# A change to a kernel

A Trainium2 kernel in raw Bass. Each change is traced through the code before it is run; then its result is given, and at the end why.

## The inputs

From the reference program:

~~~python
kernel_name = 'mk_xattn_seq_d1_seqx_r2_34e14f'
~~~

The reference program's inputs, by name, type and shape:

~~~text
x: float32 [8, 512, 1024]
ctx_2048: float32 [8, 512, 1024]
mask_BxS2_bf1: bool [8, 512]
L0_xattn_Wq: float32 [1024, 1024]
L0_xattn_Wk: float32 [1024, 1024]
L0_xattn_Wv: float32 [1024, 1024]
L0_xattn_Wo: float32 [1024, 1024]
L0_xattn_ln_gamma: float32 [1024]
L0_xattn_ln_beta: float32 [1024]
L0_xattn_gate: float32 [1]
~~~

## The kernel

This version passes the check below. Parts that the changes do not touch are left out, as marked.

~~~python
from contextlib import ExitStack
import numpy as np
import concourse.bass as bass
from concourse import mybir
F32 = mybir.dt.float32
F32R = mybir.dt.float32r
U8 = mybir.dt.uint8
ACT = mybir.ActivationFunctionType
ALU = mybir.AluOpType
P = 128
B, T, D = 8, 512, 1024
HD = 64
KT = D // P
PAIRS = D // P
TB = T // P
X_BY_V, A_BY_V = (), ()
FIRST_BY_V = range(KT // 2)
SCALE = HD ** -0.5
EPS = 1e-5
MASKED = -1.0e30
WQ, WK, WV, WO = range(4)
LAST = B * PAIRS - 1
FIRST_SPLITS = [(WQ, 0), (WK, 0), (WV, 0), (WQ, 1), (WK, 1)]
BODY_SPLITS = [[(WV, 1), (WQ, 2), (WK, 2)]]
BODY_SPLITS += [[(WV, k + 1), (WQ, k + 2), (WK, k + 2), (WO, k - 1)] for k in range(1, PAIRS - 2)]
BODY_SPLITS += [[(WV, PAIRS - 1), (WO, PAIRS - 1), (WO, PAIRS - 3)], [(WO, PAIRS - 2)]]
ORDER = FIRST_SPLITS + [one for some in BODY_SPLITS for one in some]
NUMBER = {one: m for m, one in enumerate(ORDER)}
SPLITS = len(ORDER)
CTX_LOADS = {1: (0, 1), 2: (2,), 3: (3,)}
ROW_STATS = {(2, 1): (0,), (3, 0): (1, 2), (3, 1): (3,), (4, 0): (4,), (4, 1): (5,), (5, 0): (6, 7)}
MOMENTS = {(4, 0): 0, (5, 0): 1}
NORM = {(4, 1): 0, (5, 0): 1, (5, 1): 2, (6, 0): 3}
MASK_BODY = 2
FILL = ((5, 4, 7, 2, 18), (5, 4, 9, 2, 16))
assert all(sum(f) == 3 * KT * 3 // 2 for f in FILL)
def xattn_kernel(nc, xT, ctx, mask, wts, gamma, beta, gate, yT, kept_hi, kept_lo, sums):
    es = ExitStack()
    with es:
        def sb(name, shape, dt=F32):
            return es.enter_context(nc.sbuf_tensor(name, shape, dt))
        def banks(name, n):
            return es.enter_context(nc.psum_tensor(name, [P, n, T], F32))
        def sem(name):
            return es.enter_context(nc.semaphore(name))
        xy = sb("xy", [P, 2, KT, T])
        cx = sb("cx", [P, TB, D])
        x_hi, x_lo = sb("x_hi", [P, KT, T], F32R), sb("x_lo", [P, KT, T], F32R)
        a_hi, a_lo = sb("a_hi", [P, KT, T], F32R), sb("a_lo", [P, KT, T], F32R)
        w_raw = sb("w_raw", [P, 2, D])
        w_hi, w_lo = sb("w_hi", [P, 4, D], F32R), sb("w_lo", [P, 4, D], F32R)
# ... lines 52 to 65 left out
        ident = sb("ident", [P, P])
        bn = sb("bn", [P, TB, 2, 6])
        mv = sb("mv", [P, TB, 2])
        nmean, vpe, rstd, nhalf = (sb(n, [P, TB]) for n in ("nmean", "vpe", "rstd", "nhalf"))
        gam, bet = sb("gam", [P, KT]), sb("bet", [P, KT])
        gate_in, tg = sb("gate_in", [P, 1]), sb("tg", [P, 1])
        sc = banks("sc", TB)
# ... lines 73 to 75 left out
        before_hi, before_lo, last_hi, last_lo = x_hi[:, 0], x_lo[:, 0], x_hi[:, 1], x_lo[:, 1]
        pj_both = banks("pj", 2)
        pj = [pj_both[:, 0], pj_both[:, 1]]
        const_ld, x_ld, mask_ld = sem("const_ld"), sem("x_ld"), sem("mask_ld")
        ctx_ld = [sem(f"ctx_ld{s}") for s in range(TB)]
        x_free, a_free = sem("x_free"), sem("a_free")
        x_first, ctx_first = ([sem(f"{n}_first{i}") for i in range(4)] for n in ("x", "ctx"))
        w_ld = [sem("w_ld0"), sem("w_ld1")]
        w_out = [sem(f"w_out{n}") for n in range(4)]
# ... lines 85 to 89 left out
        init_done, row_done, mask_done, mrow_done = sem("init_done"), sem("row_done"), sem("mask_done"), sem("mrow_done")
# ... lines 91 to 93 left out
        ql_done, kl_done, vl_done = sem("ql_done"), sem("kl_done"), sem("vl_done")
        oadd_done, acc_done = sem("oadd_done"), sem("acc_done")
        bn_done, stat_done, eps_done = sem("bn_done"), sem("stat_done"), sem("eps_done")
        xlv_done, alv_done = sem("xlv_done"), sem("alv_done")
        tg_done, exp_done, vt_done, vh_done = sem("tg_done"), sem("exp_done"), sem("vt_done"), sem("vh_done")
        qh_done, kh_done, ph_done = sem("qh_done"), sem("kh_done"), sem("ph_done")
        otmp_done, oh_done, whi_done = sem("otmp_done"), sem("oh_done"), sem("whi_done")
        xh_done, at_done, ah_done = sem("xh_done"), sem("at_done"), sem("ah_done")
        ident_done, nhalf_done, wlo_done = sem("ident_done"), sem("nhalf_done"), sem("wlo_done")
        pl_done, sum_done, om_done, ol_done = sem("pl_done"), sem("sum_done"), sem("om_done"), sem("ol_done")
        rstd_done, centre_done, z_done, xlp_done, alp_done = sem("rstd_done"), sem("centre_done"), sem("z_done"), sem("xlp_done"), sem("alp_done")
# ... lines 105 to 107 left out
        def f32(ap):
            return ap.bitcast(F32)
        def ge(eng, s, value):
            if not isinstance(value, int) or value > 0:
                eng.wait_ge(s, value)
        def at(i):
            return cx[:, :, i * P:(i + 1) * P]
        def blocks(ap):
            return ap.rearrange("p (s t) -> p s t", s=TB)
        halves = (slice(0, HD), slice(HD, P))
        groups = [slice(32 * g, 32 * (g + 1)) for g in range(4)]
        def splits(b, kind, pair):
            return isinstance(b, int) and b == 0 and (kind, pair) in NUMBER
        def low_of(b, i, mine):
            if isinstance(b, int) and b == -1:
                by_v = i in FIRST_BY_V
                return by_v, (i if by_v else i - len(FIRST_BY_V)) + 1
            by_v = i in mine
            same = [n for n in range(KT) if (n in mine) == by_v]
            return by_v, b * len(same) + (KT // 2 + same.index(i) + 1)
        def w_arrived(kind, pair):
            return pair * 32 - 32 * (PAIRS - (3 if kind == WO else 1))
        block = es.enter_context(nc.Block())
        def run_bodies(body, last_body):
            for k in range(LAST):
                b, j = divmod(k, PAIRS)
                kind = "switch" if j == PAIRS - 1 else "prepare" if j == PAIRS - 2 and b < B - 1 else "plain"
                body(k, b, j, kind)
            last_body(LAST)
        @block.sync
        def _(sp):
# ... lines 139 to 143 left out
            def load_raw(kind, pair):
                m = NUMBER[kind, pair]
                sp.wait_ge(wlo_done, m - 1)
                sp.dma_start(w_raw[:, m % 2], wts[kind][pair]).then_inc(w_ld[m % 2], 16)
                keep_w(m - 2)
# ... lines 149 to 161 left out
            def load_mask(b):
                sp.dma_start(mask_u8[:], mask[bass.ds(b, 1), :].to_broadcast((P, T))).then_inc(mask_ld, 16)
# ... lines 164 to 174 left out
                    sp.dma_start(r_four[32 * g:32 * (g + 1)],
                                 sums[:, g // 2].rearrange("(c j) b -> j c b", c=4)).then_inc(rx_done, 16)
            def load_ctx(b, i):
                sp.wait_ge(alv_done, b * len(A_BY_V) + KT // 2)
                sp.nop(nofuse=True)
                sp.wait_ge(alp_done, b * (KT - len(A_BY_V)) + KT // 2)
                sp.nop(nofuse=True)
                sp.dma_start(cx[:, i], ctx[bass.ds(b + 1, 1), i * P:(i + 1) * P].rearrange("a p d -> p (a d)")
                             ).then_inc(ctx_ld[i], 16)
# ... lines 184 to 255 left out
            def last_batch():
# ... lines 257 to 276 left out
                for count, n in enumerate((0, 2, 1, 3)):
                    sp.wait_ge(acc_done, 4 * LAST + count - (2 if n == 3 else 3))
                    sp.dma_start(yT[b, :, n * 2 * T:(n + 1) * 2 * T],
                                 xy[:, b % 2, 2 * n:2 * n + 2].rearrange("p k t -> p (k t)")).then_inc(y_st, 16)
                sp.wait_ge(y_st, 16 * (B - 1) + 16 * TB)
            sp.dma_start(w_raw[:, 0], wts[WQ][0]).then_inc(w_ld[0], 16)
            for s in range(TB):
                sp.dma_start(cx[:, s], ctx[0, s * P:(s + 1) * P]).then_inc(ctx_first[s], 16)
            sp.dma_start(gam[:], gamma).then_inc(const_ld, 16)
            sp.dma_start(bet[:], beta).then_inc(const_ld, 16)
            sp.dma_start(gate_in[:], gate.to_broadcast((P, 1))).then_inc(const_ld, 16)
            load_mask(0)
            for c in range(4):
                sp.dma_start(xy[:, 0, 2 * c:2 * c + 2].rearrange("p k t -> p (k t)"),
                             xT[0, :, c * 2 * T:(c + 1) * 2 * T]).then_inc(x_first[c], 16)
            sp.dma_start(w_raw[:, 1], wts[WK][0]).then_inc(w_ld[1], 16)
            for one in FIRST_SPLITS[2:]:
                load_raw(*one)
            first_batch()
# ... lines 296 to 298 left out
        @block.tensor
        def _(pe):
            def scores(k, h, kind):
                if h == 0:
                    pe.wait_ge(ql_done, k * 2 + 2)
                    pe.wait_ge(qh_done, k * 4 + 4)
                    pe.wait_ge(kl_done, k * 2 + 2)
                    pe.wait_ge(kh_done, k * 4 + 4)
                ge(pe, acc_done, k * 4 - (6 if h and kind != "last" else 8))
                for i in range(2):
                    ge(pe, sub_done, k * 4 + 2 * h + i - 1)
                    for s in (2 * i, 2 * i + 1):
                        cols = slice(s * P, (s + 1) * P)
                        pe.matmul(sc[:, s], kt[:, h, 0, cols], qt[:, h, 0], start=True, stop=False)
                        mm = pe.matmul(sc[:, s], kt[:, h, 1, cols], qt[:, h, 1], start=False, stop=True)
                    mm.then_inc(s_done, 1)
            def turn_v(k):
                pe.wait_ge(vt_done, k + 1)
                for s in range(TB):
                    mm = pe.transpose(pj[0][:, s * P:(s + 1) * P], vt[:, s * P:(s + 1) * P], ident[:])
                mm.then_inc(vtr_done, 1)
            def values(k, h, i):
                if i == 0:
# ... lines 322 to 356 left out
            def projections(k, b, kind):
                first = isinstance(k, int) and k == -1
                for w, dst, done, s_hi, s_lo in ((WQ, pj[1], q_done, x_hi, x_lo), (WK, pj[0], k_done, a_hi, a_lo),
                                                 (WV, pj[1], v_done, a_hi, a_lo)):
                    if isinstance(k, int) and (w, k + 1) in NUMBER:
                        pe.wait_ge(wlo_done, NUMBER[w, k + 1] + 1)
                    else:
                        pe.wait_ge(w_in[w], w_arrived(w, k + 1))
                    if w == WQ:
                        ge(pe, vt_done, k + 1)
                    elif w == WK:
                        ge(pe, vl_done, k + 1)
                    else:
                        pe.wait_ge(qh_done, k * 4 + 8)
                        pe.wait_ge(ql_done, k * 2 + 4)
                    for i in range(KT):
                        if kind == "switch" and w != WV:
                            by_v, count = low_of(b, i, X_BY_V if w == WQ else A_BY_V)
                            if w == WQ:
                                pe.wait_ge(xlv_done if by_v else xlp_done, count)
                            else:
                                pe.wait_ge(alv_done if by_v else alp_done, count)
                        cols = slice(i * P, (i + 1) * P)
                        pe.matmul(dst, w_hi[:, w, cols], s_hi[:, i], start=i == 0, stop=False)
                        yield
                        pe.matmul(dst, w_hi[:, w, cols], s_lo[:, i], start=False, stop=False)
                        yield
                        mm = pe.matmul(dst, w_lo[:, w, cols], s_hi[:, i], start=False, stop=i == KT - 1)
                        if i == KT - 1:
                            mm.then_inc(done, 1)
                        elif kind == "prepare" and w != WK:
                            mm.then_inc(x_free if w == WQ else a_free, 1)
                        yield
            def turn_ctx(k, b, i):
                if i == 0:
                    pe.wait_ge(z_done, b * TB + 2 * TB)
                if not (isinstance(k, int) and k == -1) and i in (0, 4):
                    pe.wait_ge(sub_done, k * 4 + (2 if i == 0 else 4))
                if i >= 2:
                    pe.wait_ge(at_done, b * KT + (KT + i - 1))
                for s in range(TB):
                    mm = pe.transpose(sc[:, 2 + i % 2, s * P:(s + 1) * P], cx[:, s, i * P:(i + 1) * P], ident[:])
                mm.then_inc(ct_done, 1)
            def take(stream, n):
                for _ in range(n):
                    next(stream, None)
            def body(k, b, j, kind):
                stream = projections(k, b, kind)
                for h in range(2):
                    f = FILL[h]
                    if kind == "switch" and h == 0:
                        pe.wait_ge(at_done, b * KT + 2 * KT)
                    if kind == "prepare" and h == 1:
                        pe.wait_ge(at_done, b * KT + (KT + 4))
                    if isinstance(k, int) and k == 0 and h == 0:
                        pe.wait_ge(mrow_done, 2)
                        pe.wait_ge(init_done, 5)
                    if j == 0 and h == 0 and not (isinstance(k, int) and k == 0):
                        pe.wait_ge(mrow_done, b * 2 + 2)
                    scores(k, h, kind)
                    take(stream, f[0])
                    before = (k, 0) if h else (k - 1, 1)
                    started = h or not (isinstance(k, int) and k == 0)
                    if started:
                        values(*before, 0)
                    late = f[2] if kind == "switch" and h else 0
                    take(stream, f[1] + late)
                    if started:
                        values(*before, 1)
                    if h == 0:
                        turn_v(k)
                    take(stream, f[2] - late)
                    out_step(k, h, 0, kind)
                    if kind == "prepare":
                        turn_ctx(k, b, 4 * h)
                        turn_ctx(k, b, 4 * h + 1)
                    take(stream, f[3] if kind != "prepare" else f[3] + 4)
                    out_step(k, h, 1, kind)
                    if kind == "prepare":
                        turn_ctx(k, b, 4 * h + 2)
                        turn_ctx(k, b, 4 * h + 3)
                    take(stream, f[4] if kind != "prepare" else f[4] - 4)
# ... lines 439 to 443 left out
            def before_pair(n, dst):
                for c in range(2):
                    out_block(LAST - 1, WV, 2 * n + c, dst[:, c], before_hi, before_lo, done=False,
                              wait=n == 0 and c == 0)
            def last_pair(n, dst):
                for c in range(2):
                    mm = out_block(LAST, WQ, 2 * n + c, dst[:, c], last_hi, last_lo, first=False,
                                   wait=n == 0 and c == 0)
                    if n == 3 or c == 1:
                        mm.then_inc(op_done, 1)
# ... lines 454 to 494 left out
                pe.wait_ge(acc_done, 4 * k - 3)
                before_pair(3, upper)
                last_pair(3, upper)
            stream = projections(-1, -1, "switch")
            pe.wait_ge(ident_done, 2)
            for i in range(KT):
                turn_ctx(-1, -1, i)
                take(stream, 3)
            take(stream, 6 * KT)
            pe.wait_ge(at_done, KT)
            run_bodies(body, last_body)
        @block.scalar
        def _(act):
            def split_w(b, kind, pair, slot=None):
                if not splits(b, kind, pair):
                    return
                m = NUMBER[kind, pair]
                slot = kind if slot is None else slot
                act.wait_ge(w_ld[m % 2], 16 * (m // 2 + 1))
                ge(act, w_out[slot], 32 * PAIRS if slot != kind else 32 * pair)
                act.copy(w_hi[:, slot], w_raw[:, m % 2]).then_inc(whi_done, 1)
            def gather_maxima(k, h):
                act.wait_ge(mo_done, k * 2 + h + 1)
                for c in range(1, 4):
                    act.copy(m_four[groups[0], c], m_four[groups[c], 0]).then_inc(mf_done, 1)
            def hand_out_maxima(k, h):
                act.wait_ge(ma_done, k * 2 + h + 1)
                for g in range(1, 4):
                    act.copy(m_all[groups[g]], m_all[groups[0]]).then_inc(mv_done, 1)
            def copy_vt(k):
                act.wait_ge(v_done, k + 1)
                ge(act, vtr_done, k)
                act.copy(vt[:], pj[1]).then_inc(vt_done, 1)
# ... lines 528 to 539 left out
            def q_high(k, h):
                act.wait_ge(q_done, k + 2)
                ge(act, s_done, k * 4 + 2 * h + 2)
                half, other = halves[h], halves[1 - h]
                act.copy(qt[half, h, 0], pj[1][half]).then_inc(qh_done, 1)
                act.copy(qt[other, h, 0], pj[1][half]).then_inc(qh_done, 1)
            def k_high(k, h):
                act.wait_ge(k_done, k + 2)
                ge(act, s_done, k * 4 + 4)
                half = halves[h]
                act.copy(kt[half, h, 0], pj[0][half]).then_inc(kh_done, 1)
                act.copy(kt[half, h, 1], pj[0][half]).then_inc(kh_done, 1)
            def o_move(k, h):
                act.wait_ge(pv_done, k * 4 + 2 * h + 2)
                ge(act, oadd_done, k * 2 + h - 1)
                act.copy(o_tmp[halves[h]], pv[h][halves[1 - h], 0]).then_inc(otmp_done, 1)
            def moments(b, pair):
                rows = slice(0, TB) if b < 0 else slice(2 * pair, 2 * pair + 2)
                act.wait_ge(bn_done, b * 3 * TB + (6 * TB if b < 0 or pair else 4 * TB + 3))
                act.activation(vpe[:, rows], mv[:, rows, 1], ACT.Identity, bias=eps[:]).then_inc(stat_done, 1)
                act.mul(nmean[:, rows], mv[:, rows, 0], -1.0).then_inc(stat_done, 1)
            def norm_quarter(b, s):
                act.wait_ge(stat_done, b * 4 + 4 + 2 * (s // 2))
                act.activation(cx[:, s], cx[:, s], ACT.Identity, bias=nmean[:, s:s + 1]).then_inc(centre_done, 1)
                act.wait_ge(rstd_done, b * 2 + 2 + s // 2)
                act.wait_ge(centre_done, b * TB + s + 1)
                act.mul(cx[:, s], cx[:, s], rstd[:, s:s + 1]).then_inc(z_done, 1)
            def mask_rows(k, b):
                act.wait_ge(mask_ld, b * 16 + 32)
                act.nop(nofuse=True)
                ge(act, s_done, k * 4 + 4)
                act.nop(nofuse=True)
                for h, row in ((0, HD), (1, 0)):
                    act.activation(kt[row:row + 1, h, 1], mask_u8[row:row + 1], ACT.Identity, bias=masked[row:row + 1],
                                   scale=-MASKED).then_inc(mrow_done, 1)
            def o_high(k, out=o_hi[:], src=r_b[:]):
                act.wait_ge(om_done, k + 1)
                if k < LAST - 1:
                    ge(act, op_done, k * 4)
                act.copy(out, src).then_inc(oh_done, 1)
            def x_high(k, b, i, parity):
                if isinstance(b, int) and b == -1:
                    act.wait_ge(x_first[i // 2], 16)
                else:
                    if i == 0:
                        act.wait_ge(x_ld, b * 64 + 64)
                    if i < KT - 1:
                        act.wait_ge(x_free, b * (KT - 1) + i + 1)
                    else:
                        act.wait_ge(q_done, k + 2)
                act.copy(x_hi[:, i], xy[:, bass.ds(parity, 1), i].rearrange("p a t -> p (a t)")).then_inc(xh_done, 1)
            def a_float(b, i):
                act.wait_ge(ct_done, b * KT + (KT + i + 1))
                act.activation(at(i), blocks(sc[:, 2 + i % 2]), ACT.Identity,
                               bias=bet[:, i:i + 1], scale=gam[:, i:i + 1]).then_inc(at_done, 1)
            def a_high(k, b, i):
                act.wait_ge(at_done, b * KT + (KT + i + 1))
                if i < KT - 1:
                    act.wait_ge(a_free, b * (KT - 1) + i + 1)
                else:
                    act.wait_ge(v_done, k + 1)
                act.copy(blocks(a_hi[:, i]), at(i)).then_inc(ah_done, 1)
            def body(k, b, j, kind):
                begun = not (isinstance(k, int) and k == 0)
                copy_vt(k)
                if not (isinstance(k, int) and k < 2):
                    o_high(k - 2)
                if (j, 0) in NORM and b < B - 1:
# ... lines 608 to 610 left out
                        a_high(k, b, i)
                gather_maxima(k, 0)
                hand_out_maxima(k, 0)
                if kind == "switch":
                    for i in range(KT // 2, KT):
                        a_high(k, b, i)
                split_w(b, WV, j + 1)
# ... lines 618 to 667 left out
            def last_body(k):
# ... lines 669 to 686 left out
                o_high(k, last_hi, last_r)
            act.wait_ge(w_ld[0], 16)
            act.copy(w_hi[:, WQ], w_raw[:, 0]).then_inc(whi_done, 1)
            act.wait_ge(eps_done, 1)
            moments(-1, 0)
            for i in range(KT):
                x_high(-1, -1, i, 0)
            act.wait_ge(const_ld, 48)
            act.activation(tg[:], gate_in[:], ACT.Tanh).then_inc(tg_done, 1)
            for i in range(KT):
                a_float(-1, i)
                if i == 1:
                    act.wait_ge(w_ld[1], 16)
                    act.copy(w_hi[:, WK], w_raw[:, 1]).then_inc(whi_done, 1)
            act.wait_ge(w_ld[0], 32)
            act.copy(w_hi[:, WV], w_raw[:, 0]).then_inc(whi_done, 1)
            act.wait_ge(init_done, 5)
            mask_rows(-1, -1)
            q_high(-1, 0)
            q_high(-1, 1)
            act.wait_ge(w_ld[1], 32)
            act.wait_ge(w_out[WQ], 32)
            act.copy(w_hi[:, WQ], w_raw[:, 1]).then_inc(whi_done, 1)
            k_high(-1, 0)
            k_high(-1, 1)
            act.wait_ge(w_ld[0], 48)
            act.wait_ge(w_out[WK], 32)
            act.copy(w_hi[:, WK], w_raw[:, 0]).then_inc(whi_done, 1)
            run_bodies(body, last_body)
        @block.vector
        def _(dve):
# ... lines 718 to 758 left out
            def q_low(k, h):
                dve.wait_ge(qh_done, k * 4 + 2 * h + 6)
                half = halves[h]
                dve.tensor_tensor(qt[half, h, 1], pj[1][half], f32(qt[half, h, 0]), ALU.subtract).then_inc(ql_done, 1)
            def k_low(k, h):
                dve.wait_ge(kh_done, k * 4 + 2 * h + 6)
                half, other = halves[h], halves[1 - h]
                dve.tensor_tensor(kt[other, h, 0], pj[0][half], f32(kt[half, h, 0]), ALU.subtract).then_inc(kl_done, 1)
# ... lines 767 to 783 left out
            def x_low(b, i, parity):
                dve.wait_ge(xh_done, b * KT + (KT + i + 1))
                dve.tensor_tensor(x_lo[:, i], xy[:, bass.ds(parity, 1), i].rearrange("p a t -> p (a t)"), f32(x_hi[:, i]),
                                  ALU.subtract).then_inc(xlv_done, 1)
            def a_low(b, i):
                dve.wait_ge(ah_done, b * KT + (KT + i + 1))
                dve.tensor_tensor(blocks(a_lo[:, i]), at(i), f32(blocks(a_hi[:, i])), ALU.subtract).then_inc(alv_done, 1)
            def mask_factor(b, parity):
                dve.wait_ge(mask_ld, b * 16 + 32)
                dve.nop(nofuse=True)
                dve.tensor_reduce(out=best[:], in_=mask_u8[:], op=ALU.max, axis=mybir.AxisListType.X).then_inc(mask_done, 1)
                dve.wait_ge(mask_done, b * 4 + 5)
                dve.tensor_scalar(some[:], best[:], 1.0, None, ALU.is_ge).then_inc(mask_done, 1)
                dve.wait_ge(mask_done, b * 4 + 6)
                dve.reciprocal(some_inv[:], some[:]).then_inc(mask_done, 1)
                dve.wait_ge(mask_done, b * 4 + 7)
                dve.nop(nofuse=True)
                dve.tensor_scalar(tg_b[:, bass.ds(parity, 1)], tg[:], some[:], some_inv[:], ALU.mult,
                                  ALU.mult).then_inc(mask_done, 1)
            def row_stats(b, i):
                s, half = divmod(i, 2)
                if isinstance(b, int) and b == -1:
                    dve.wait_ge(ctx_first[s], 16)
                elif half == 0:
                    dve.wait_ge(ctx_ld[s], b * 16 + 16)
                dve.bn_stats(bn[:, s, half], cx[:, s, half * T:(half + 1) * T]).then_inc(bn_done, 1)
            def row_moments(b, pair):
                dve.wait_ge(bn_done, b * 3 * TB + (3 * TB + 2 * TB if b < 0 else 4 * TB + pair * (TB + 2)))
                for s in range(TB) if b < 0 else (2 * pair, 2 * pair + 1):
                    dve.bn_aggr(mv[:, s], bn[:, s].rearrange("p a c -> p (a c)")).then_inc(bn_done, 1)
            def body(k, b, j, kind):
                begun = not (isinstance(k, int) and k == 0)
                stats = {} if b == B - 1 else ROW_STATS
                block_maxima(k, 0, 0)
                block_maxima(k, 0, 1)
                group_maxima(k, 0)
                key_maxima(k, 0)
                spread_maxima(k, 0)
                subtract(k, 0, 0)
                subtract(k, 0, 1)
                if kind == "prepare":
                    accumulate(k, 0, 0, 0, 0, b % 2)
                v_low(k)
                if begun:
                    o_add(k - 1, 1)
                    column_sums(k - 1, 1)
                if kind == "prepare":
                    accumulate(k, 0, 1, 1, 0, b % 2)
                else:
                    accumulate_both(k, b, j, 0, kind)
                for i in stats.get((j, 0), ()):
                    row_stats(b, i)
                if stats and (j, 0) in MOMENTS:
                    row_moments(b, MOMENTS[j, 0])
                if stats and j == MASK_BODY:
                    mask_factor(b, (b + 1) % 2)
                q_low(k, 0)
                block_maxima(k, 1, 0)
                block_maxima(k, 1, 1)
                group_maxima(k, 1)
                key_maxima(k, 1)
                q_low(k, 1)
                spread_maxima(k, 1)
                subtract(k, 1, 0)
                subtract(k, 1, 1)
                if begun:
                    inverse_sums(k - 1)
                accumulate_both(k, b, j, 1, kind)
                k_low(k, 0)
                k_low(k, 1)
                o_add(k, 0)
                column_sums(k, 0)
                for i in stats.get((j, 1), ()):
                    row_stats(b, i)
# ... lines 858 to 928 left out
            for h in range(2):
                dve.tensor_copy(kt[halves[1 - h], h, 1], m_b[halves[1 - h]]).then_inc(init_done, 1)
                dve.tensor_copy(qt[halves[1 - h], h, 1], r_b[halves[1 - h]]).then_inc(init_done, 1)
            for i in range(2 * TB):
                row_stats(-1, i)
            row_moments(-1, 0)
            dve.wait_ge(rstd_done, 1)
            dve.wait_ge(stat_done, 2)
            dve.nop(nofuse=True)
            for s in range(2):
                dve.tensor_scalar(cx[:, s], cx[:, s], nmean[:, s:s + 1], rstd[:, s:s + 1], ALU.add,
                                  ALU.mult).then_inc(z_done, 1)
            for i in FIRST_BY_V:
                x_low(-1, i, 0)
            for i in range(KT):
                dve.wait_ge(at_done, i + 1)
                dve.tensor_copy(blocks(a_hi[:, i]), at(i)).then_inc(ah_done, 1)
                if i in FIRST_BY_V:
                    a_low(-1, i)
            dve.wait_ge(tg_done, 1)
            mask_factor(-1, 0)
            q_low(-1, 0)
            q_low(-1, 1)
            k_low(-1, 0)
            k_low(-1, 1)
            run_bodies(body, last_body)
        @block.gpsimd
        def _(pool):
            def split_w(b, kind, pair, slot=None):
                if not splits(b, kind, pair):
                    return
                m = NUMBER[kind, pair]
                slot = kind if slot is None else slot
                pool.wait_ge(whi_done, m + 1)
                pool.tensor_tensor(w_lo[:, slot], w_raw[:, m % 2], f32(w_hi[:, slot]),
                                   ALU.subtract).then_inc(wlo_done, 1)
# ... lines 965 to 976 left out
            def o_low(k):
                pool.wait_ge(oh_done, k + 1)
                pool.tensor_tensor(o_lo[:], r_b[:], f32(o_hi[:]), ALU.subtract).then_inc(ol_done, 1)
            def deviations(b, pair):
                rows = slice(0, TB) if b < 0 else slice(2 * pair, 2 * pair + 2)
                pool.wait_ge(stat_done, 2 if b < 0 else b * 4 + 4 + 2 * pair)
                pool.tensor_tensor(rstd[:, rows], vpe[:, rows], nhalf[:, rows], ALU.pow).then_inc(rstd_done, 1)
            def first_norm():
                pool.wait_ge(rstd_done, 1)
                for s in range(2, TB):
                    pool.tensor_scalar(cx[:, s], cx[:, s], nmean[:, s:s + 1], rstd[:, s:s + 1], ALU.add,
                                       ALU.mult).then_inc(z_done, 1)
            def x_low(b, i, parity):
                pool.wait_ge(xh_done, b * KT + (KT + i + 1))
                pool.nop(nofuse=True)
                pool.tensor_tensor(x_lo[:, i], xy[:, bass.ds(parity, 1), i].rearrange("p a t -> p (a t)"),
                                   f32(x_hi[:, i]), ALU.subtract).then_inc(xlp_done, 1)
            def a_low(b, i):
                pool.wait_ge(ah_done, b * KT + (KT + i + 1))
                pool.tensor_tensor(blocks(a_lo[:, i]), at(i), f32(blocks(a_hi[:, i])),
                                   ALU.subtract).then_inc(alp_done, 1)
            def body(k, b, j, kind):
                begun = not (isinstance(k, int) and k == 0)
                split_w(b, WV, j + 1)
                if kind == "prepare":
                    for i in range(3):
                        x_low(b, i, (b + 1) % 2)
                if kind == "switch":
                    for i in range(6):
                        a_low(b, i)
                p_low(k, 0, 0)
                if kind == "switch":
                    a_low(b, 6)
                    a_low(b, 7)
                p_low(k, 0, 1)
                key_sums(k, 0)
                if (j, 0) in MOMENTS and b < B - 1:
                    deviations(b, MOMENTS[j, 0])
                split_w(b, WQ, j + 2)
                if kind == "prepare":
                    split_w(b, WO, PAIRS - 1, WQ)
                    for i in range(3, KT):
                        x_low(b, i, (b + 1) % 2)
                split_w(b, WK, j + 2)
                if begun:
                    o_scale(k - 1)
                p_low(k, 1, 0)
                p_low(k, 1, 1)
                split_w(b, WO, j - 1)
                if begun:
                    o_low(k - 1)
                key_sums(k, 1)
# ... lines 1029 to 1040 left out
                               pattern=[[-1, P]], channel_multiplier=1).then_inc(ident_done, 1)
            pool.wait_ge(nhalf_done, 1)
            split_w(0, WQ, 0)
            deviations(-1, 0)
            first_norm()
            for i in range(KT // 2, KT):
                x_low(-1, i, 0)
            split_w(0, WK, 0)
            for i in range(KT // 2, KT):
                a_low(-1, i)
            for one in FIRST_SPLITS[2:]:
                split_w(0, *one)
            run_bodies(body, last_body)
def kernel(**inputs):
    import concourse.bacc as bacc
    from concourse.bass_utils import run_bass_kernel_spmd
    def arr(name):
        return np.asarray(inputs[name])
    def lay(a):
        return np.ascontiguousarray(a)
    def projection(w):
        return lay(w.reshape(PAIRS, P, KT, P).transpose(0, 3, 2, 1)).reshape(PAIRS, P, D)
    arrays = {
        "xT": lay(arr("x").reshape(B, T, KT, P).transpose(0, 3, 2, 1)).reshape(B, P, KT * T),
        "ctx": lay(arr("ctx_2048")),
        "mask": lay(arr("mask_BxS2_bf1")).view(np.uint8),
        "wq": projection(arr("L0_xattn_Wq")),
        "wk": projection(arr("L0_xattn_Wk")),
        "wv": projection(arr("L0_xattn_Wv")),
        "wo": lay(arr("L0_xattn_Wo").T).reshape(PAIRS, P, D),
        "gamma": lay(arr("L0_xattn_ln_gamma").reshape(KT, P).T),
        "beta": lay(arr("L0_xattn_ln_beta").reshape(KT, P).T),
        "gate": lay(arr("L0_xattn_gate").reshape(1, 1)),
    }
    nc = bacc.Bacc("TRN2", target_bir_lowering=False, num_devices=1, dynamic_dma_scratch_size=1024)
    t = {n: nc.dram_tensor(f"in_{n}", a.shape, mybir.dt.from_np(a.dtype), kind="ExternalInput").ap()
         for n, a in arrays.items()}
    y = nc.dram_tensor("out_y", (B, P, KT * T), F32, kind="ExternalOutput").ap()
    kept = {n: nc.dram_tensor(f"kept_{n}", (4, PAIRS, P, D), F32, kind="Internal").ap() for n in ("hi", "lo")}
    sums = nc.dram_tensor("sums", (P, 2, 16), F32, kind="Internal").ap()
    xattn_kernel(nc, t["xT"], t["ctx"], t["mask"], [t["wq"], t["wk"], t["wv"], t["wo"]],
                 t["gamma"], t["beta"], t["gate"], y, kept["hi"], kept["lo"], sums)
    r = run_bass_kernel_spmd(nc, [{f"in_{n}": a for n, a in arrays.items()}], core_ids=[0])
    out = np.asarray(r.results[0]["out_y"]).reshape(B, P, KT, T).transpose(0, 3, 2, 1)
    return np.ascontiguousarray(out).reshape(B, T, D)
~~~

## The check

Each version is built for the chip and then run in the instruction-level simulator with its race detector on. The run must end, and the outputs must be finite and agree with the reference within bounds. A version can fail by a data race, a semaphore race, a deadlock, NaN or inf, wrong values, a read of memory that it has not written, or a refusal by the build. The simulator fills memory that was never written with NaN and refuses most reads of bytes that still belong to an earlier tile. The race detector takes semaphore waits and drains, with what follows from them, as order. Queue order serves between TensorE's matmuls and transposes, except in the row-tile case below; on another engine it does not order a compute instruction's write after an earlier compute instruction's read, whatever the distance. It also counts as data races, when nothing orders them, two engines on one PSUM bank and 32-partition quadrant, reads included; two matmuls from different row tiles of one tiling mode into one bank and quadrant; and two Pool instructions in which different Q7 cores both read or both write the same 16 partitions, the cores being counted from each operand's start partition. A wait on an engine's compute instruction covers its earlier compute instructions. Most reads of SBUF or PSUM bytes last written under another tensor's name are refused, padding included.

## Change 1, to the kernel above

~~~diff
--- before.py
+++ after.py
@@ -13,8 +13,8 @@
 KT = D // P
 PAIRS = D // P
 TB = T // P
-X_BY_V, A_BY_V = (), ()
 FIRST_BY_V = range(KT // 2)
+FIRST_HIGH = range(1, KT, 2)
 SCALE = HD ** -0.5
 EPS = 1e-5
 MASKED = -1.0e30
@@ -76,7 +76,7 @@
         before_hi, before_lo, last_hi, last_lo = x_hi[:, 0], x_lo[:, 0], x_hi[:, 1], x_lo[:, 1]
         pj_both = banks("pj", 2)
         pj = [pj_both[:, 0], pj_both[:, 1]]
-        const_ld, x_ld, mask_ld = sem("const_ld"), sem("x_ld"), sem("mask_ld")
+        const_ld, gate_ld, x_ld, mask_ld = sem("const_ld"), sem("gate_ld"), sem("x_ld"), sem("mask_ld")
         ctx_ld = [sem(f"ctx_ld{s}") for s in range(TB)]
         x_free, a_free = sem("x_free"), sem("a_free")
         x_first, ctx_first = ([sem(f"{n}_first{i}") for i in range(4)] for n in ("x", "ctx"))
@@ -98,7 +98,7 @@
         tg_done, exp_done, vt_done, vh_done = sem("tg_done"), sem("exp_done"), sem("vt_done"), sem("vh_done")
         qh_done, kh_done, ph_done = sem("qh_done"), sem("kh_done"), sem("ph_done")
         otmp_done, oh_done, whi_done = sem("otmp_done"), sem("oh_done"), sem("whi_done")
-        xh_done, at_done, ah_done = sem("xh_done"), sem("at_done"), sem("ah_done")
+        xh_done, at_done, ah_done, ahv_done = sem("xh_done"), sem("at_done"), sem("ah_done"), sem("ahv_done")
         ident_done, nhalf_done, wlo_done = sem("ident_done"), sem("nhalf_done"), sem("wlo_done")
         pl_done, sum_done, om_done, ol_done = sem("pl_done"), sem("sum_done"), sem("om_done"), sem("ol_done")
         rstd_done, centre_done, z_done, xlp_done, alp_done = sem("rstd_done"), sem("centre_done"), sem("z_done"), sem("xlp_done"), sem("alp_done")
@@ -112,19 +112,20 @@
                 eng.wait_ge(s, value)
         def at(i):
             return cx[:, :, i * P:(i + 1) * P]
+        def ctx_banks(b):
+            return (0, 1, 2, 3) if b == -1 else (2, 3)
         def blocks(ap):
             return ap.rearrange("p (s t) -> p s t", s=TB)
         halves = (slice(0, HD), slice(HD, P))
         groups = [slice(32 * g, 32 * (g + 1)) for g in range(4)]
         def splits(b, kind, pair):
             return isinstance(b, int) and b == 0 and (kind, pair) in NUMBER
-        def low_of(b, i, mine):
-            if isinstance(b, int) and b == -1:
-                by_v = i in FIRST_BY_V
-                return by_v, (i if by_v else i - len(FIRST_BY_V)) + 1
-            by_v = i in mine
-            same = [n for n in range(KT) if (n in mine) == by_v]
-            return by_v, b * len(same) + (KT // 2 + same.index(i) + 1)
+        def x_low_is(b, i):
+            if b == -1 and i in FIRST_BY_V:
+                return xlv_done, i + 1
+            return xlp_done, b * KT + (KT // 2 + i + 1)
+        def a_low_is(b, i):
+            return (alv_done, i + 1) if b == -1 else (alp_done, b * KT + i + 1)
         def w_arrived(kind, pair):
             return pair * 32 - 32 * (PAIRS - (3 if kind == WO else 1))
         block = es.enter_context(nc.Block())
@@ -175,9 +176,9 @@
                     sp.dma_start(r_four[32 * g:32 * (g + 1)],
                                  sums[:, g // 2].rearrange("(c j) b -> j c b", c=4)).then_inc(rx_done, 16)
             def load_ctx(b, i):
-                sp.wait_ge(alv_done, b * len(A_BY_V) + KT // 2)
+                sp.wait_ge(alv_done, KT)
                 sp.nop(nofuse=True)
-                sp.wait_ge(alp_done, b * (KT - len(A_BY_V)) + KT // 2)
+                ge(sp, alp_done, b * KT)
                 sp.nop(nofuse=True)
                 sp.dma_start(cx[:, i], ctx[bass.ds(b + 1, 1), i * P:(i + 1) * P].rearrange("a p d -> p (a d)")
                              ).then_inc(ctx_ld[i], 16)
@@ -280,16 +281,16 @@
                                  xy[:, b % 2, 2 * n:2 * n + 2].rearrange("p k t -> p (k t)")).then_inc(y_st, 16)
                 sp.wait_ge(y_st, 16 * (B - 1) + 16 * TB)
             sp.dma_start(w_raw[:, 0], wts[WQ][0]).then_inc(w_ld[0], 16)
+            for c in range(4):
+                sp.dma_start(xy[:, 0, 2 * c:2 * c + 2].rearrange("p k t -> p (k t)"),
+                             xT[0, :, c * 2 * T:(c + 1) * 2 * T]).then_inc(x_first[c], 16)
             for s in range(TB):
                 sp.dma_start(cx[:, s], ctx[0, s * P:(s + 1) * P]).then_inc(ctx_first[s], 16)
             sp.dma_start(gam[:], gamma).then_inc(const_ld, 16)
             sp.dma_start(bet[:], beta).then_inc(const_ld, 16)
-            sp.dma_start(gate_in[:], gate.to_broadcast((P, 1))).then_inc(const_ld, 16)
+            sp.dma_start(w_raw[:, 1], wts[WK][0]).then_inc(w_ld[1], 16)
             load_mask(0)
-            for c in range(4):
-                sp.dma_start(xy[:, 0, 2 * c:2 * c + 2].rearrange("p k t -> p (k t)"),
-                             xT[0, :, c * 2 * T:(c + 1) * 2 * T]).then_inc(x_first[c], 16)
-            sp.dma_start(w_raw[:, 1], wts[WK][0]).then_inc(w_ld[1], 16)
+            sp.dma_start(gate_in[:], gate.to_broadcast((P, 1))).then_inc(gate_ld, 16)
             for one in FIRST_SPLITS[2:]:
                 load_raw(*one)
             first_batch()
@@ -299,11 +300,10 @@
         @block.tensor
         def _(pe):
             def scores(k, h, kind):
-                if h == 0:
-                    pe.wait_ge(ql_done, k * 2 + 2)
-                    pe.wait_ge(qh_done, k * 4 + 4)
-                    pe.wait_ge(kl_done, k * 2 + 2)
-                    pe.wait_ge(kh_done, k * 4 + 4)
+                pe.wait_ge(ql_done, k * 2 + h + 1)
+                pe.wait_ge(qh_done, k * 4 + 2 * h + 2)
+                pe.wait_ge(kl_done, k * 2 + h + 1)
+                pe.wait_ge(kh_done, k * 4 + 2 * h + 2)
                 ge(pe, acc_done, k * 4 - (6 if h and kind != "last" else 8))
                 for i in range(2):
                     ge(pe, sub_done, k * 4 + 2 * h + i - 1)
@@ -314,6 +314,8 @@
                     mm.then_inc(s_done, 1)
             def turn_v(k):
                 pe.wait_ge(vt_done, k + 1)
+                pe.wait_ge(kh_done, k * 4 + 4)
+                pe.wait_ge(kl_done, k * 2 + 2)
                 for s in range(TB):
                     mm = pe.transpose(pj[0][:, s * P:(s + 1) * P], vt[:, s * P:(s + 1) * P], ident[:])
                 mm.then_inc(vtr_done, 1)
@@ -371,11 +373,7 @@
                         pe.wait_ge(ql_done, k * 2 + 4)
                     for i in range(KT):
                         if kind == "switch" and w != WV:
-                            by_v, count = low_of(b, i, X_BY_V if w == WQ else A_BY_V)
-                            if w == WQ:
-                                pe.wait_ge(xlv_done if by_v else xlp_done, count)
-                            else:
-                                pe.wait_ge(alv_done if by_v else alp_done, count)
+                            pe.wait_ge(*(x_low_is(b, i) if w == WQ else a_low_is(b, i)))
                         cols = slice(i * P, (i + 1) * P)
                         pe.matmul(dst, w_hi[:, w, cols], s_hi[:, i], start=i == 0, stop=False)
                         yield
@@ -392,10 +390,11 @@
                     pe.wait_ge(z_done, b * TB + 2 * TB)
                 if not (isinstance(k, int) and k == -1) and i in (0, 4):
                     pe.wait_ge(sub_done, k * 4 + (2 if i == 0 else 4))
-                if i >= 2:
-                    pe.wait_ge(at_done, b * KT + (KT + i - 1))
+                ring = ctx_banks(b)
+                if i >= len(ring):
+                    pe.wait_ge(at_done, b * KT + (KT + i - len(ring) + 1))
                 for s in range(TB):
-                    mm = pe.transpose(sc[:, 2 + i % 2, s * P:(s + 1) * P], cx[:, s, i * P:(i + 1) * P], ident[:])
+                    mm = pe.transpose(sc[:, ring[i % len(ring)], s * P:(s + 1) * P], cx[:, s, i * P:(i + 1) * P], ident[:])
                 mm.then_inc(ct_done, 1)
             def take(stream, n):
                 for _ in range(n):
@@ -414,6 +413,8 @@
                     if j == 0 and h == 0 and not (isinstance(k, int) and k == 0):
                         pe.wait_ge(mrow_done, b * 2 + 2)
                     scores(k, h, kind)
+                    if k == 0 and h == 0:
+                        take(first, 3 * KT)
                     take(stream, f[0])
                     before = (k, 0) if h else (k - 1, 1)
                     started = h or not (isinstance(k, int) and k == 0)
@@ -495,12 +496,15 @@
                 pe.wait_ge(acc_done, 4 * k - 3)
                 before_pair(3, upper)
                 last_pair(3, upper)
-            stream = projections(-1, -1, "switch")
+            first = projections(-1, -1, "switch")
+            take(first, 3 * KT)
             pe.wait_ge(ident_done, 2)
+            for i in range(3):
+                turn_ctx(-1, -1, i)
             for i in range(KT):
-                turn_ctx(-1, -1, i)
-                take(stream, 3)
-            take(stream, 6 * KT)
+                take(first, 3)
+                if i + 3 < KT:
+                    turn_ctx(-1, -1, i + 3)
             pe.wait_ge(at_done, KT)
             run_bodies(body, last_body)
         @block.scalar
@@ -554,14 +558,14 @@
                 ge(act, oadd_done, k * 2 + h - 1)
                 act.copy(o_tmp[halves[h]], pv[h][halves[1 - h], 0]).then_inc(otmp_done, 1)
             def moments(b, pair):
-                rows = slice(0, TB) if b < 0 else slice(2 * pair, 2 * pair + 2)
-                act.wait_ge(bn_done, b * 3 * TB + (6 * TB if b < 0 or pair else 4 * TB + 3))
+                rows = slice(2 * pair, 2 * pair + 2)
+                act.wait_ge(bn_done, b * 3 * TB + (6 * TB if pair else 4 * TB + (2 if b < 0 else 3)))
                 act.activation(vpe[:, rows], mv[:, rows, 1], ACT.Identity, bias=eps[:]).then_inc(stat_done, 1)
                 act.mul(nmean[:, rows], mv[:, rows, 0], -1.0).then_inc(stat_done, 1)
             def norm_quarter(b, s):
-                act.wait_ge(stat_done, b * 4 + 4 + 2 * (s // 2))
+                act.wait_ge(stat_done, b * 4 + 6 + 2 * (s // 2))
                 act.activation(cx[:, s], cx[:, s], ACT.Identity, bias=nmean[:, s:s + 1]).then_inc(centre_done, 1)
-                act.wait_ge(rstd_done, b * 2 + 2 + s // 2)
+                act.wait_ge(rstd_done, b * 2 + 3 + s // 2)
                 act.wait_ge(centre_done, b * TB + s + 1)
                 act.mul(cx[:, s], cx[:, s], rstd[:, s:s + 1]).then_inc(z_done, 1)
             def mask_rows(k, b):
@@ -590,18 +594,19 @@
                 act.copy(x_hi[:, i], xy[:, bass.ds(parity, 1), i].rearrange("p a t -> p (a t)")).then_inc(xh_done, 1)
             def a_float(b, i):
                 act.wait_ge(ct_done, b * KT + (KT + i + 1))
-                act.activation(at(i), blocks(sc[:, 2 + i % 2]), ACT.Identity,
+                act.activation(at(i), blocks(sc[:, ctx_banks(b)[i % len(ctx_banks(b))]]), ACT.Identity,
                                bias=bet[:, i:i + 1], scale=gam[:, i:i + 1]).then_inc(at_done, 1)
             def a_high(k, b, i):
                 act.wait_ge(at_done, b * KT + (KT + i + 1))
-                if i < KT - 1:
+                if b >= 0 and i < KT - 1:
                     act.wait_ge(a_free, b * (KT - 1) + i + 1)
-                else:
+                elif b >= 0:
                     act.wait_ge(v_done, k + 1)
                 act.copy(blocks(a_hi[:, i]), at(i)).then_inc(ah_done, 1)
             def body(k, b, j, kind):
                 begun = not (isinstance(k, int) and k == 0)
-                copy_vt(k)
+                if begun:
+                    copy_vt(k)
                 if not (isinstance(k, int) and k < 2):
                     o_high(k - 2)
                 if (j, 0) in NORM and b < B - 1:
@@ -611,6 +616,11 @@
                         a_high(k, b, i)
                 gather_maxima(k, 0)
                 hand_out_maxima(k, 0)
+                if k == 0:
+                    act.wait_ge(w_ld[0], 48)
+                    act.wait_ge(w_out[WK], 32)
+                    act.copy(w_hi[:, WK], w_raw[:, 0]).then_inc(whi_done, 1)
+                    copy_vt(k)
                 if kind == "switch":
                     for i in range(KT // 2, KT):
                         a_high(k, b, i)
@@ -688,30 +698,30 @@
             act.wait_ge(w_ld[0], 16)
             act.copy(w_hi[:, WQ], w_raw[:, 0]).then_inc(whi_done, 1)
             act.wait_ge(eps_done, 1)
-            moments(-1, 0)
             for i in range(KT):
                 x_high(-1, -1, i, 0)
-            act.wait_ge(const_ld, 48)
-            act.activation(tg[:], gate_in[:], ACT.Tanh).then_inc(tg_done, 1)
+            moments(-1, 0)
+            moments(-1, 1)
+            act.wait_ge(w_ld[1], 16)
+            act.copy(w_hi[:, WK], w_raw[:, 1]).then_inc(whi_done, 1)
+            q_high(-1, 0)
+            q_high(-1, 1)
+            act.wait_ge(const_ld, 32)
             for i in range(KT):
                 a_float(-1, i)
-                if i == 1:
-                    act.wait_ge(w_ld[1], 16)
-                    act.copy(w_hi[:, WK], w_raw[:, 1]).then_inc(whi_done, 1)
+                if i in FIRST_HIGH:
+                    a_high(-1, -1, i)
+            act.wait_ge(gate_ld, 16)
+            act.activation(tg[:], gate_in[:], ACT.Tanh).then_inc(tg_done, 1)
+            act.wait_ge(init_done, 5)
+            mask_rows(-1, -1)
             act.wait_ge(w_ld[0], 32)
             act.copy(w_hi[:, WV], w_raw[:, 0]).then_inc(whi_done, 1)
-            act.wait_ge(init_done, 5)
-            mask_rows(-1, -1)
-            q_high(-1, 0)
-            q_high(-1, 1)
+            k_high(-1, 0)
+            k_high(-1, 1)
             act.wait_ge(w_ld[1], 32)
             act.wait_ge(w_out[WQ], 32)
             act.copy(w_hi[:, WQ], w_raw[:, 1]).then_inc(whi_done, 1)
-            k_high(-1, 0)
-            k_high(-1, 1)
-            act.wait_ge(w_ld[0], 48)
-            act.wait_ge(w_out[WK], 32)
-            act.copy(w_hi[:, WK], w_raw[:, 0]).then_inc(whi_done, 1)
             run_bodies(body, last_body)
         @block.vector
         def _(dve):
@@ -786,7 +796,12 @@
                 dve.tensor_tensor(x_lo[:, i], xy[:, bass.ds(parity, 1), i].rearrange("p a t -> p (a t)"), f32(x_hi[:, i]),
                                   ALU.subtract).then_inc(xlv_done, 1)
             def a_low(b, i):
-                dve.wait_ge(ah_done, b * KT + (KT + i + 1))
+                if i in FIRST_HIGH:
+                    dve.wait_ge(ah_done, FIRST_HIGH.index(i) + 1)
+                else:
+                    dve.wait_ge(at_done, i + 1)
+                    dve.tensor_copy(blocks(a_hi[:, i]), at(i)).then_inc(ahv_done, 1)
+                    dve.wait_ge(ahv_done, i // 2 + 1)
                 dve.tensor_tensor(blocks(a_lo[:, i]), at(i), f32(blocks(a_hi[:, i])), ALU.subtract).then_inc(alv_done, 1)
             def mask_factor(b, parity):
                 dve.wait_ge(mask_ld, b * 16 + 32)
@@ -808,8 +823,8 @@
                     dve.wait_ge(ctx_ld[s], b * 16 + 16)
                 dve.bn_stats(bn[:, s, half], cx[:, s, half * T:(half + 1) * T]).then_inc(bn_done, 1)
             def row_moments(b, pair):
-                dve.wait_ge(bn_done, b * 3 * TB + (3 * TB + 2 * TB if b < 0 else 4 * TB + pair * (TB + 2)))
-                for s in range(TB) if b < 0 else (2 * pair, 2 * pair + 1):
+                dve.wait_ge(bn_done, b * 3 * TB + (4 * TB + pair * (TB + 2)))
+                for s in (2 * pair, 2 * pair + 1):
                     dve.bn_aggr(mv[:, s], bn[:, s].rearrange("p a c -> p (a c)")).then_inc(bn_done, 1)
             def body(k, b, j, kind):
                 begun = not (isinstance(k, int) and k == 0)
@@ -929,26 +944,24 @@
             for h in range(2):
                 dve.tensor_copy(kt[halves[1 - h], h, 1], m_b[halves[1 - h]]).then_inc(init_done, 1)
                 dve.tensor_copy(qt[halves[1 - h], h, 1], r_b[halves[1 - h]]).then_inc(init_done, 1)
-            for i in range(2 * TB):
-                row_stats(-1, i)
-            row_moments(-1, 0)
-            dve.wait_ge(rstd_done, 1)
-            dve.wait_ge(stat_done, 2)
-            dve.nop(nofuse=True)
-            for s in range(2):
+            for i in FIRST_BY_V:
+                x_low(-1, i, 0)
+            for pair in range(2):
+                for i in range(TB * pair, TB * pair + TB):
+                    row_stats(-1, i)
+                row_moments(-1, pair)
+            for s in range(1, TB):
+                dve.wait_ge(rstd_done, s // 2 + 1)
+                dve.wait_ge(stat_done, s // 2 * 2 + 2)
+                dve.nop(nofuse=True)
                 dve.tensor_scalar(cx[:, s], cx[:, s], nmean[:, s:s + 1], rstd[:, s:s + 1], ALU.add,
                                   ALU.mult).then_inc(z_done, 1)
-            for i in FIRST_BY_V:
-                x_low(-1, i, 0)
+            q_low(-1, 0)
+            q_low(-1, 1)
             for i in range(KT):
-                dve.wait_ge(at_done, i + 1)
-                dve.tensor_copy(blocks(a_hi[:, i]), at(i)).then_inc(ah_done, 1)
-                if i in FIRST_BY_V:
-                    a_low(-1, i)
+                a_low(-1, i)
             dve.wait_ge(tg_done, 1)
             mask_factor(-1, 0)
-            q_low(-1, 0)
-            q_low(-1, 1)
             k_low(-1, 0)
             k_low(-1, 1)
             run_bodies(body, last_body)
@@ -978,21 +991,19 @@
                 pool.wait_ge(oh_done, k + 1)
                 pool.tensor_tensor(o_lo[:], r_b[:], f32(o_hi[:]), ALU.subtract).then_inc(ol_done, 1)
             def deviations(b, pair):
-                rows = slice(0, TB) if b < 0 else slice(2 * pair, 2 * pair + 2)
-                pool.wait_ge(stat_done, 2 if b < 0 else b * 4 + 4 + 2 * pair)
+                rows = slice(2 * pair, 2 * pair + 2)
+                pool.wait_ge(stat_done, b * 4 + 6 + 2 * pair)
                 pool.tensor_tensor(rstd[:, rows], vpe[:, rows], nhalf[:, rows], ALU.pow).then_inc(rstd_done, 1)
             def first_norm():
                 pool.wait_ge(rstd_done, 1)
-                for s in range(2, TB):
-                    pool.tensor_scalar(cx[:, s], cx[:, s], nmean[:, s:s + 1], rstd[:, s:s + 1], ALU.add,
-                                       ALU.mult).then_inc(z_done, 1)
+                pool.tensor_scalar(cx[:, 0], cx[:, 0], nmean[:, 0:1], rstd[:, 0:1], ALU.add, ALU.mult).then_inc(z_done, 1)
             def x_low(b, i, parity):
                 pool.wait_ge(xh_done, b * KT + (KT + i + 1))
                 pool.nop(nofuse=True)
                 pool.tensor_tensor(x_lo[:, i], xy[:, bass.ds(parity, 1), i].rearrange("p a t -> p (a t)"),
                                    f32(x_hi[:, i]), ALU.subtract).then_inc(xlp_done, 1)
             def a_low(b, i):
-                pool.wait_ge(ah_done, b * KT + (KT + i + 1))
+                pool.wait_ge(ah_done, b * KT + (len(FIRST_HIGH) + i + 1))
                 pool.tensor_tensor(blocks(a_lo[:, i]), at(i), f32(blocks(a_hi[:, i])),
                                    ALU.subtract).then_inc(alp_done, 1)
             def body(k, b, j, kind):
@@ -1041,14 +1052,12 @@
                                pattern=[[-1, P]], channel_multiplier=1).then_inc(ident_done, 1)
             pool.wait_ge(nhalf_done, 1)
             split_w(0, WQ, 0)
-            deviations(-1, 0)
-            first_norm()
             for i in range(KT // 2, KT):
                 x_low(-1, i, 0)
-            split_w(0, WK, 0)
-            for i in range(KT // 2, KT):
-                a_low(-1, i)
-            for one in FIRST_SPLITS[2:]:
+            deviations(-1, 0)
+            deviations(-1, 1)
+            first_norm()
+            for one in FIRST_SPLITS[1:]:
                 split_w(0, *one)
             run_bodies(body, last_body)
 def kernel(**inputs):
~~~

### Trace

1. The diff in order.
   - Constants: `X_BY_V, A_BY_V` go, `FIRST_HIGH = range(1, KT, 2)` = 1,3,5,7 comes. New semaphores `gate_ld`, `ahv_done`.
   - `ctx_banks`: four `sc` banks for b = -1, banks 2,3 otherwise. `low_of` becomes `x_low_is` and `a_low_is`. `load_ctx` thresholds change.
   - SP: x loads move before ctx, WK0 earlier, gate last on `gate_ld`.
   - PE: `scores` waits per head; `turn_v` gains kh/kl waits; `turn_ctx` uses the ring; the first WV projection moves into body 0.
   - ACT: moments split in pairs, `norm_quarter` thresholds, prologue reordered, the WK1 split and `copy_vt(0)` in body 0.
   - DVE: `a_low`, `row_moments`, prologue order. Pool: `deviations`, `first_norm`, `a_low` threshold, prologue order.

2. Removed names. Printed users of `X_BY_V`, `A_BY_V` and `low_of` are all replaced. An unseen user cannot be ruled out from the page, and the verdict does not rest on one. `first` in PE's `body` is a closure name, assigned before `run_bodies`. Every printed assignment of `first` in a nested function is in `projections`, which is separate.

3. Is the bn/stat/rstd counting whole? DVE: stats 0..3 bring `bn_done` to 4; `row_moments(-1,0)` waits -12+16 = 4 and leaves 6; stats 4..7 give 10; the pair 1 wait is -12+16+6 = 10, leaving 12. ACT waits -12+18 = 6, then -12+24 = 12. `stat_done` reaches 2, then 4; Pool waits -4+6 = 2 and 4; `rstd_done` is 1, 2. Batch 0: `norm_quarter` waits stat 6 and 8 and rstd 3 and 4, and `deviations` waits 6 and 8, matching the two extra increments. For b = 0, ACT's bn wait 19 equals 12+5+2, and 24 is the pair 1 end. The counts agree.

4. Can the in-place normalisation overwrite cx rows still being read? DVE s=1 waits rstd 1 and stat 2; stat 2 follows ACT's bn wait 6, so stats 0..3 have completed. s=2,3 wait rstd 2 and stat 4, behind bn 12. Pool takes s=0 after stat 4. `z_done` gets 1 from Pool and 3 from DVE, and PE waits for 4, the whole total. Two engines share the semaphore, but no wait uses a partial sum, and ACT's increments come only in the bodies. Ordered.

5. First Q projection. `take(first, 24)` issues WQ exactly, as the generator yields after each matmul. Waits: wlo 1, `xlv_done` 1..4 for i 0..3, `xlp_done` -8+4+i+1 = 1..4 for i 4..7. ACT does all `x_high` before moments, and DVE does `x_low` before stats. Pool likewise does its four x lows before deviations. No cycle. Batch 0: `xlp_done` threshold 4+i+1, and Pool had 4 before. Correct.

6. Ring of four banks. `turn_ctx` 0..2, then K step 0, turn 3, K step 1, turn 4, and so on. Turn 4 returns to bank 0 and waits `at_done` 1; turn 7 uses bank 3 and waits 4, after `a_float(3)` read it. `a_float(i)` picks the same `ring[i % 4]`. K step i waits `alv_done` i+1, which needs transposes 0..i, all issued by then. Could scores(0,0) hit a bank ACT still reads? `pe.wait_ge(at_done, KT)` stands before the bodies. For b >= 0 the wait is b*8+8+i-1, as before.

7. `a_hi` in the prologue. Even i: DVE waits `at_done` i+1, copies, waits `ahv_done` i//2+1 (1,2,3,4), subtracts. Odd i: ACT `a_high` waits `at_done` i+1, then `ah_done` 1..4; DVE waits index+1. `ah_done` ends at 4, so Pool's b=0 wait 4+i+1 fits, since ACT makes all eight there. `alp_done` starts at 0: `a_low_is(0,i)` is i+1. Does `load_ctx(0)` overwrite cx early? It waits `alv_done` 8, after every DVE read and, through `ah_done` 4, ACT's odd reads. For b=1 `alp_done` 8 covers Pool's reads. Closed by those lines.

8. Q and K copies. `q_high(-1,h)` waits `q_done` 1; its s_done thresholds are -2 and 0, skipped. `q_low` waits qh 2 and 4. While ACT reads pj[1] partitions 64-127, DVE reads 0-63, so the quadrants differ; by the Trainium skill's PSUM page only the same bank and quadrant collides. The same holds for pj[0].

9. The looser `scores`. h=0 waits ql 2k+1, qh 4k+2, kl 2k+1, kh 4k+2: exactly head 0's writes, in program order of ACT and DVE. h=1 waits the old totals. What did the old full wait protect besides operands? pj[0], holding K while `k_high`/`k_low(k-1,1)` read it. The next PE writer there is `turn_v(k)`, which now waits kh 4k+4 and kl 2k+2; WK waits `vl_done` later still. pj[1] is next written by WV, behind qh 4k+8 and ql 2k+4 of its own step, and by WQ behind `vt_done`. Rewrites of kt wait s_done 4k+4, behind the h=1 wait on kl 2k+2. For k=0, 1 and 54 the pattern is equal. `last_body` is partly unseen.

10. WV of k=-1 inside body 0: it waits wlo 3, qh 4, ql 2, then raises `v_done` to 1. ACT reaches `copy_vt(0)` after the maxima of (0,0). Those need scores(0,0), issued before WV on PE. PE's next WQ waits `vt_done` 1. DVE's subtract needs `hand_out_maxima`, which ACT issues before `copy_vt(0)`. No printed cycle.

11. Weight splits. whi order is WQ0, WK0, WV0, WQ1, then WK1 in body 0: m = 0..4. Pool's loop for m=4 waits whi 5 before entering its bodies. Does ACT need Pool first? It needs `mo_done` and `ma_done` from DVE; their bodies are not printed, and the printed ACT steps wait on no Pool work of body 0. `w_ld[0]` 48 needs load m=4, which waits wlo 3, given by m=2. `w_out[WK]` 32 follows `keep_w(1)`, called in load m=3. Overwriting w_hi[WK] comes after `k_high`, which waited `k_done` 1; w_hi[WQ] comes after `q_done` 1. WV1 (m=5) is copied after `copy_vt(0)` waited `v_done` 1. PE's WK for pair 1 waits wlo 5. These hold.

12. Constants. `const_ld` now totals 32 and ACT waits 32 for gamma and beta; tanh waits `gate_ld` 16, one DMA. Full totals are used, as the Trainium skill's DMA page asks. ACT's tanh precedes DVE's `tg_done` wait. `mask_rows(-1,-1)` waits mask 16 and init 5. No operand is on an illegal engine: Pool's new accesses are all SBUF.

13. Weighing. No certain fault appears. The riskiest access is `turn_v(k)` writing pj[0] after head 0 scores no longer wait for head 1's K split; `pe.wait_ge(kl_done, k * 2 + 2)` and the kh line close it. Second is Pool waiting for whi 5 outside its body, which the printed chain satisfies. Residual risk lies in unseen waits on changed counters. The forecast is a pass.

Verdict before the run: it passes the check (chance of passing: 84 in 100).

### Result

The version passed the check. It also gave the right result on a Trainium2 chip.

## Why change 1 passed

A near version failed with a data race:

~~~text
PsumBankConflict: PSUM bank conflict (core 0): PE WRITE(pj) and the earlier DVE READ(pj) both use PSUM bank 6, partitions 64-95, and nothing orders them: the earlier instruction is DVE instruction #68 and engine PE is only synchronized with DVE instructions through #67.
Prior Instruction I-18504 : DVE TensorTensor wait:S[kh_done]>=8 out=[dt.float32r@kt_set+1024:[[2048, 64], [1, 512]]] in=[dt.float32@pj_set+65536:[[1024, 64], [1, 512]], dt.float32@kt_set+132096:[[2048, 64], [1, 512]]] op=AluOpType.subtract  update:S[kl_done]++1
[cut]
~~~

From that version to this one:

~~~diff
--- before.py
+++ after.py
@@ -315,4 +315,6 @@
             def turn_v(k):
                 pe.wait_ge(vt_done, k + 1)
+                pe.wait_ge(kh_done, k * 4 + 4)
+                pe.wait_ge(kl_done, k * 2 + 2)
                 for s in range(TB):
                     mm = pe.transpose(pj[0][:, s * P:(s + 1) * P], vt[:, s * P:(s + 1) * P], ident[:])
~~~

The easiest place to break is `pj[0]`. It holds K of the next pair until `k_high` and `k_low` have split both heads, and `turn_v` is the next printed writer. The old `scores` waited at `h == 0` for `kl_done` `k * 2 + 2`, so it covered head 1's split as well. Now head 0 waits only for `k * 2 + h + 1`.

In the near version, the DVE read waits `kh_done` >= 8, which is `k_low(0, 1)`: 0 + 2 + 6. It reads `pj[0]` from partition 64, in bank 6, and raises `kl_done` to 4. `scores(1, 0)` waits only for 3, which matches PE being synchronized through DVE #67 while the read is #68. The message does not name the writing instruction; it is likely a transpose of `turn_v(1)`.

The two added waits are 8 on `kh_done` and 4 on `kl_done` at k = 1. The second orders the DVE read that the message names; the first orders ACT's reads of the same bank directly. `projections` writes `pj[0]` for WK only after `vl_done`, behind this read in DVE's program.

The deciding rule is in the message and in the Trainium skill's PSUM page: two engines may not be in one bank and quadrant at once. On the chip, only the passing version is reported as run.

The trace in hindsight. The forecast was right. Step 9 decided it: it asked what the old full wait protected besides operands, named `pj[0]`, and closed it with kh 4k+4 and kl 2k+2 in `turn_v`. Step 13 ranked the same access as riskiest, and the near version's message confirms it. Steps 10 and 11 rested partly on left-out lines: the bodies of `block_maxima`, `group_maxima`, `key_maxima`, `spread_maxima`, `subtract` and `keep_w`, which decide what the maxima and `subtract` wait for and when `w_out` rises. The pass settles those doubts for this run, along with the unseen users of the removed names in step 2 and the unseen part of `last_body` in step 9.

To carry over. When a wait that covered both heads is split into one wait per head, list every buffer the old wait also freed, and check that the next writer of each PSUM bank waits for the last head's reads on every reading engine.
